# A change to a kernel

A Trainium2 kernel in raw Bass. Each change is traced through the code before it is run; then its result is given, and at the end why.

## The inputs

From the reference program:

~~~python
kernel_name = 'mk_flamingo_gated_d1_seqx_r4_957b65'
~~~

The reference program's inputs, by name, type and shape:

~~~text
x: float32 [4, 512, 512]
ctx_2048: float32 [4, 1601, 512]
g_xattn: float32 [1]
g_ffn: float32 [1]
L0_xattn_q_w: float32 [512, 512]
L0_xattn_q_b: float32 [512]
L0_xattn_k_w: float32 [512, 512]
L0_xattn_k_b: float32 [512]
L0_xattn_v_w: float32 [512, 512]
L0_xattn_v_b: float32 [512]
L0_xattn_k_img_w: float32 [512, 512]
L0_xattn_k_img_b: float32 [512]
L0_xattn_v_img_w: float32 [512, 512]
L0_xattn_v_img_b: float32 [512]
L0_xattn_o_w: float32 [512, 512]
L0_xattn_o_b: float32 [512]
L0_xattn_norm_q_w: float32 [512]
L0_xattn_norm_k_w: float32 [512]
L0_xattn_norm_k_img_w: float32 [512]
L0_ffn_w_gate: float32 [512, 8]
L0_ffn_w_gate_up: float32 [8, 512, 512]
L0_ffn_w_down: float32 [8, 256, 512]
L0_ffn_w_sh_gate_up: float32 [512, 2048]
L0_ffn_w_sh_down: float32 [1024, 512]
~~~

## The kernel

This version passes the check below. Parts that the changes do not touch are left out, as marked.

~~~python
import numpy as np
from contextlib import ExitStack
import concourse.bass as bass
from concourse import mybir
F32 = mybir.dt.float32
F32R = mybir.dt.float32r
U32 = mybir.dt.uint32
ACT = mybir.ActivationFunctionType
ALU = mybir.AluOpType
AX = mybir.AxisListType
NB = 4
D = 512
LQ = 512
NTXT, NIMG = 1344, 257
NK = NTXT + NIMG
NKP = NK + 1
NKT = 13
SCALE = 1.0 / float(np.sqrt(np.float32(32.0)))
NE = 8
class Queue:
    def __init__(self, eng, sem):
        self.eng, self.sem, self.n, self.seen = eng, sem, 0, {}
    def wait(self, *handles):
        for h in handles:
            if h is not None and self.seen.get(h[0].name, 0) < h[1]:
                self.eng.wait_ge(*h)
                self.seen[h[0].name] = h[1]
    def do(self, fn, *waits, mark=True):
        self.wait(*waits)
        ins = fn(self.eng)
        if mark:
            ins.then_inc(self.sem, 1)
            self.n += 1
            return (self.sem, self.n)
        return None
    def dma(self, slot, fn, *waits):
        self.wait(*waits)
        fn(self.eng).then_inc(slot.sem, 16)
        slot.n += 16
        return (slot.sem, slot.n)
class Slot:
    def __init__(self, sem):
        self.sem, self.n = sem, 0
class Banks:
    def __init__(self, banks):
        self.banks, self.at, self.readers = banks, 0, [[] for _ in banks]
    def take(self):
        i = self.at % len(self.banks)
        self.at += 1
        r, self.readers[i] = self.readers[i], []
        return self.banks[i], i, r
    def read_by(self, i, handle):
        self.readers[i].append(handle)
def flamingo_program(nc, ap):
    ctx = ExitStack()
    with ctx:
        def sem(name):
            return ctx.enter_context(nc.semaphore(name))
        PE, DVE, ACTQ, POOL, SP = (Queue(e, sem(n)) for e, n in (
            (nc.tensor, "c_pe"), (nc.vector, "c_dve"), (nc.scalar, "c_act"), (nc.gpsimd, "c_pool"), (nc.sync, "c_sp")))
        slots = []
        def slot(name):
            slots.append(Slot(sem(name)))
            return slots[-1]
        def sb(stack, name, shape, dt):
            return stack.enter_context(nc.sbuf_tensor(name, shape, dt))
        ps = ctx.enter_context(nc.psum_tensor("ps", [128, 8, 512], F32))
        KHd = nc.dram_tensor("KHd", (NB, D, NKP), F32).ap()
        KLd = nc.dram_tensor("KLd", (NB, D, NKP), F32).ap()
        Vd = nc.dram_tensor("Vd", (NB, NK, D), F32).ap()
        QHd = nc.dram_tensor("QHd", (NB, D, LQ), F32).ap()
        QLd = nc.dram_tensor("QLd", (NB, D, LQ), F32).ap()
        def barrier():
            h = [(q.sem, q.n) for q in (PE, DVE, ACTQ, POOL) if q.n] + [(s.sem, s.n) for s in slots if s.n]
            for q in (PE, DVE, ACTQ, POOL, SP):
                q.wait(*h)
        def three(out, ah, al, bh, bl, first, last, *waits):
            PE.do(lambda e: e.matmul(out, ah, bh, start=first, stop=False), *waits, mark=False)
            PE.do(lambda e: e.matmul(out, ah, bl, start=False, stop=False), mark=False)
            return PE.do(lambda e: e.matmul(out, al, bh, start=False, stop=last), mark=last)
        ident = sb(ctx, "ident", [128, 128], F32)
        acc = sb(ctx, "acc", [128, 16, D], F32)
        tg = sb(ctx, "tg", [128, 2], F32)
        gin = sb(ctx, "gin", [128, 2], F32)
        st3 = sb(ctx, "st3", [128, 16, 12], F32)
        h_st3 = {}
        s_c = slot("s_c")
        h_id = SP.dma(s_c, lambda e: e.dma_start(ident[:], ap["ident"]))
        SP.dma(s_c, lambda e: e.dma_start(gin[:, 0:1], ap["g_xattn"].partition_broadcast(128)))
        h_g = SP.dma(s_c, lambda e: e.dma_start(gin[:, 1:2], ap["g_ffn"].partition_broadcast(128)))
        h_id = h_g
        h_tg = ACTQ.do(lambda e: e.activation(tg[:], gin[:], ACT.Tanh), h_g)
        Kst = [sb(ctx, "Kst0", [128, 4, NKP], F32R)]
        Qst = [sb(ctx, "Qst0", [128, 4, LQ], F32R)]
        kflat = Kst[0][:].rearrange("p a b -> p (a b)")
        def in_kst0(at, k, n):
            return kflat[:, at:at + k * n].rearrange("p (k n) -> p k n", k=k)
        mp = sb(ctx, "mp", [128, 16, 4], F32)
        mx = sb(ctx, "mx", [128, 16, 2], F32)
        mn = sb(ctx, "mn", [128, 16, 4], F32R)
        mrow = sb(ctx, "mrow", [16, LQ], F32R)
        p1 = ExitStack()
        bias = sb(p1, "bias", [128, 8, D], F32)
        QB, QNW, KB, KNW, VB, KIB, KINW, VIB = range(8)
        Whs = sb(p1, "Whs", [128, 4, 4, D], F32R)
        Wls = sb(p1, "Wls", [128, 4, 4, D], F32R)
        WQ, WK, WV, WKI, WVI = range(5)
        Wh = [in_kst0(0, 4, D)] + [Whs[:, i] for i in range(4)]
        Wl = [in_kst0(2048, 4, D)] + [Wls[:, i] for i in range(4)]
# ... lines 110 to 121 left out
        bst = sb(p1, "bst", [128, 4, 6], F32)
        s_ob, s_ind = slot("s_ob"), slot("s_ind")
        s_b, s_x, s_x0, s_w = slot("s_b"), slot("s_x"), slot("s_x0"), slot("s_w")
        s_raw = [slot(f"s_raw{i}") for i in range(2)]
        s_st = [slot(f"s_st{i}") for i in range(2)]
        s_v = [slot(f"s_v{i}") for i in range(2)]
        xv = ap["x"].rearrange("b (t p) d -> p (b t) d", p=128)
        h_x = [SP.dma(s_x0, lambda e: e.dma_start(acc[:, 0:4, :], xv[:, 0:4, :]))]
        wsplit, wfree = {}, None
        def fetch_w(name):
            return SP.dma(s_w, lambda e: e.dma_start(wraw, ap[name].rearrange("(k p) o -> p k o", p=128)), wfree)
        def split_w(w, h):
            nonlocal wfree
            hh = ACTQ.do(lambda e: e.activation(Wh[w], wraw, ACT.Copy), h)
            wfree = DVE.do(lambda e: e.tensor_sub(Wl[w], wraw, Wh[w].bitcast(F32)), h, hh)
            wsplit[w] = (hh, wfree)
# ... lines 138 to 146 left out
        st_last = [None] * 8
        def rms_root(src, rows, row_wait):
            nonlocal nst
            r = nst % 8
            nst += 1
            a = ACTQ.do(lambda e: e.activation(junk[:rows], src, ACT.Square, accum_out=st[:rows, r, 0:1]),
                        row_wait, st_last[r], (ACTQ.sem, ACTQ.n))
            b_ = DVE.do(lambda e: e.tensor_scalar(st[:rows, r, 1:2], st[:rows, r, 0:1], 1.0 / D, 1e-6, ALU.mult, ALU.add), a)
            return r, ACTQ.do(lambda e: e.activation(st[:rows, r, 2:3], st[:rows, r, 1:2], ACT.Sqrt), b_)
        def rms_scale(src, rows, root, parts):
            r, c = root
            d = DVE.do(lambda e: e.reciprocal(st[:rows, r, 3:4], st[:rows, r, 2:3]), c)
            for p0, p1_, nw in parts:
                h = DVE.do(lambda e: e.scalar_tensor_tensor(src[p0:p1_], src[p0:p1_], st[p0:p1_, r, 3:4], bias[p0:p1_, nw, :], ALU.mult, ALU.mult), d)
            st_last[r] = h
            return h
        kf_free, vf_free = [None] * 4, [None] * 2
        st_free = [[] for _ in range(2)]
        nkf = nvf = 0
        def transposed(src, rows, src_wait, hi, lo, dst_waits, extra=False):
            bank, i, free = tr.take()
            for g in range(4):
                h = PE.do(lambda e, g=g: e.transpose(ps[:, bank, g * 128:g * 128 + rows], src[:, g * 128:g * 128 + 128], ident[:rows, :rows]),
                          src_wait, h_id, *free, mark=(g == 3))
            v = ps[:, bank, :].rearrange("p (g s) -> p g s", g=4)[:, :, 0:rows]
            a = ACTQ.do(lambda e: e.activation(hi, v, ACT.Copy), h, *dst_waits)
            d = DVE.do(lambda e: e.tensor_sub(lo, v, hi.bitcast(F32)), a, *dst_waits)
            tr.read_by(i, a)
            tr.read_by(i, d)
            return a, d, h
# ... lines 177 to 180 left out
        def finish_q(b, t, slot3, hnorm):
            s, c0 = (t // 2) % 2, 128 * (t % 2)
            a, d, ht = transposed(kf[:, slot3, :], 128, hnorm, sth[:, s, :, c0:c0 + 128], stl[:, s, :, c0:c0 + 128], st_free[s])
            kf_free[slot3] = ht
            q_done.extend([a, d])
            if t % 2:
                for src, dst in ((sth, QHd), (stl, QLd)):
                    st_free[s] = [SP.dma(s_st[s], lambda e, src=src, dst=dst: e.dma_start(
                        dst[b].rearrange("(k p) s -> p k s", p=128)[:, :, 256 * s:256 * s + 256], src[:, s, :, 0:256].bitcast(F32)), *q_done)]
                q_done.clear()
        h_ln = {}
        def ln_stats(b):
            for k in range(4 * b, 4 * b + 4):
                a = DVE.do(lambda e: e.bn_stats(bst[:, k % 4, :], acc[:, k, :]), h_x[b])
            for k in range(4 * b, 4 * b + 4):
                a = DVE.do(lambda e: e.bn_aggr(lnst[:, k, 0:2], bst[:, k % 4, :]), a)
            v = lnst[:, 4 * b:4 * b + 4, :]
            a = DVE.do(lambda e: e.tensor_scalar(v[:, :, 2], v[:, :, 1], 1e-5, None, ALU.add), a)
            c = ACTQ.do(lambda e: e.activation(v[:, :, 3], v[:, :, 2], ACT.Sqrt), a)
            h_ln[b] = DVE.do(lambda e: e.reciprocal(v[:, :, 2], v[:, :, 3]), c)
        h_xn, h_xT, roots, scaled, h_q1 = {}, {}, {}, {}, {}
        KF = {}
        for i in range(-2, 18):
# ... lines 204 to 216 left out
            if 0 <= k < 16:
                xs = k % 2
                bank, bi, free = mm.take()
                for kk in range(4):
                    hq = three(ps[:, bank, :], ch[:, xs, kk, 0:128], cl[:, xs, kk, 0:128], Wh[WQ][:, kk, :], Wl[WQ][:, kk, :],
                               kk == 0, kk == 3, *h_xT[k], *wsplit[WQ], *free)
                ch_free[xs] = hq
                s3 = KF[k] = nkf % 4
                nkf += 1
                h = DVE.do(lambda e: e.tensor_tensor(kf[:, s3, :], ps[:, bank, :], bias[:, QB, :], ALU.add), hq, h_bias, kf_free[s3])
                mm.read_by(bi, h)
                roots[k] = rms_root(kf[:, s3, :], 128, h)
# ... lines 229 to 231 left out
            k = i - 2
            if 0 <= k < 16:
                finish_q(k // 4, k % 4, KF[k], scaled[k])
            if i >= 0 and i % 3 == 0 and later_w:
                w_on_way = (later_w[0][0], fetch_w(later_w.pop(0)[1]))
            if i > 0 and i % 3 == 2 and w_on_way:
                split_w(*w_on_way)
                w_on_way = None
        s_k2 = [[slot(f"s_k2{i}{j}") for j in range(2)] for i in range(2)]
        s_q2 = [slot(f"s_q2{i}") for i in range(2)]
        s_v2 = [slot(f"s_v2{i}") for i in range(2)]
        s_m2 = [slot(f"s_m2{i}") for i in range(2)]
        s_c2 = slot("s_c2")
        NG = 4 * NB
        kst_free = [[] for _ in range(2)]
        qst_free = [[] for _ in range(2)]
        vg_free = [[] for _ in range(2)]
        h_k, h_q, h_v = {}, {}, {}
        def load_group(G, *waits):
            b, g, s = G // 4, G % 4, G % 2
            rows = slice(128 * g, 128 * g + 128)
            def head_rows(d):
                return d[b, rows, :].rearrange("(j p) s -> p j s", p=32)
            def load_k(jp):
                for p0, d in ((0, KHd), (32, KHd), (64, KLd)):
                    h_k[G, jp] = SP.dma(s_k2[s][jp], lambda e: e.dma_start(
                        Kst[s][p0:p0 + 32, 2 * jp:2 * jp + 2, :].bitcast(F32), head_rows(d)[:, 2 * jp:2 * jp + 2, :]), *kst_free[s], *waits)
            load_k(0)
            for p0, d in ((0, QHd), (32, QLd), (64, QHd)):
                h_q[G] = SP.dma(s_q2[s], lambda e: e.dma_start(Qst[s][p0:p0 + 32].bitcast(F32), head_rows(d)), *qst_free[s], *waits)
            load_k(1)
        def load_values(G):
            b, g, s = G // 4, G % 4, G % 2
            rows = slice(128 * g, 128 * g + 128)
            SP.dma(s_v2[s], lambda e: e.dma_start(
                Vg[s][:, 0:12, :], Vd[b, 0:1536, rows].rearrange("(t p) d -> p t d", p=128)), *vg_free[s])
            h_v[G] = SP.dma(s_v2[s], lambda e: e.dma_start(Vg[s][0:65, 12, :], Vd[b, 1536:NK, rows]))
        CH = [(0, 512), (512, 1024), (1024, NTXT), (NTXT, NKP)]
        mdone = {}
        def max_units(G):
            s = G % 2
            last = {}
            units = []
            for j in range(4):
                for qt in range(4):
                    for c, (c0, c1) in enumerate(CH):
                        def unit(qt=qt, j=j, c=c, c0=c0, c1=c1):
                            bank, i, free = ra.take()
                            h = PE.do(lambda e: e.matmul(ps[:, bank, 0:c1 - c0], Qst[s][0:96, j, 128 * qt:128 * qt + 128],
                                                         Kst[s][0:96, j, c0:c1], start=True, stop=True), h_k[G, j // 2], h_q[G], *free)
                            h = DVE.do(lambda e: e.reduce_max(mp[:, 4 * qt + j, c:c + 1], ps[:, bank, 0:c1 - c0], AX.X), h, last.get("mpfree"))
                            ra.read_by(i, h)
                            last["h"] = h
                            last["pe"] = (PE.sem, PE.n)
                        units.append(unit)
            hs = []
            def negated():
                a = DVE.do(lambda e: e.tensor_reduce(mx[:, :, 0], mp[:, :, 0:3], axis=AX.X, op=ALU.max), last["h"], mdone.get(("mn", G - 1)))
                b_ = DVE.do(lambda e: e.tensor_copy(mx[:, :, 1], mp[:, :, 3]), last["h"])
                for k in range(2):
                    c = DVE.do(lambda e, k=k: e.tensor_scalar(mn[:, :, 2 * k], mx[:, :, k], -1.0, None, ALU.mult), a, b_)
                    hs.append(DVE.do(lambda e, k=k: e.scalar_tensor_tensor(mn[:, :, 2 * k + 1], mx[:, :, k], -1.0, mn[:, :, 2 * k].bitcast(F32), ALU.mult, ALU.subtract), c))
            def rows_of_m():
                bank, i, free = ra.take()
                for qt in range(4):
                    h = PE.do(lambda e, qt=qt: e.transpose(ps[0:16, bank, 128 * qt:128 * qt + 128],
                                                           mn[:, 4 * qt:4 * qt + 4, :].bitcast(F32), ident[:]), *hs, *free, mark=(qt == 3))
                mdone[("mn", G)] = h
                h = DVE.do(lambda e: e.tensor_copy(mrow[:], ps[0:16, bank, :]), h, mdone.get(("row", G - 1)))
                ra.read_by(i, h)
                for j in range(4):
                    mdone[G] = SP.dma(s_m2[s], lambda e, j=j: e.dma_start(Qst[s][96:100, j, :].bitcast(F32), mrow[4 * j:4 * j + 4, :].bitcast(F32)), h, *qst_free[s])
                mdone[("row", G)] = mdone[G]
            return units, negated, rows_of_m
        raw_free = [[wfree], [wfree]]
        ctf = ap["ctxT"]
        k_pending = []
        nchunk = 0
        def finish_k(b, c, j, rows, s, s3, hnorm, last, width):
            c0 = 128 * j
            a, d, ht = transposed(kf[:rows, s3, :], rows, hnorm, sth[:, s, :, c0:c0 + rows], stl[:, s, :, c0:c0 + rows], st_free[s])
            kf_free[s3] = ht
            k_done.extend([a, d])
            if c == 6:
                for q, dst in ((ACTQ, sth), (DVE, stl)):
                    if q is ACTQ:
                        k_done.append(q.do(lambda e, dst=dst: e.activation(dst[:, s, :, rows:rows + 1], dst[:, s, :, rows - 1:rows].bitcast(F32), ACT.Copy), a))
                    else:
                        k_done.append(q.do(lambda e, dst=dst: e.tensor_copy(dst[:, s, :, rows:rows + 1], dst[:, s, :, rows - 1:rows].bitcast(F32)), d))
            if last:
                for src, dst in ((sth, KHd), (stl, KLd)):
                    st_free[s] = [SP.dma(s_st[s], lambda e, src=src, dst=dst: e.dma_start(
                        dst[b].rearrange("(k p) s -> p k s", p=128)[:, :, 256 * c:256 * c + width],
                        src[:, s, :, 0:width].bitcast(F32)), *k_done)]
                k_done.clear()
        k_done = []
        h_indk, hx = [], scaled[15]
        xflat = xn[96:100].rearrange("p a b -> p (a b)")
        for c0, c1 in ((0, NKP // 2), (NKP // 2, NKP)):
# ... lines 331 to 337 left out
        def load_chunk(n):
            (b, c), s = chunks[n], n % 2
            w = 256 if c < 6 else 65
            h_raw[n] = SP.dma(s_raw[s], lambda e: e.dma_start(
                raw[:, s, :, 0:w], ctf[b].rearrange("(k p) s -> p k s", p=128)[:, :, 256 * c:256 * c + w]), *raw_free[s])
        def split_chunk(n):
            (b, c), s = chunks[n], n % 2
            w = 256 if c < 6 else 65
            hh = ACTQ.do(lambda e: e.activation(ch[:, s, :, 0:w], raw[:, s, :, 0:w], ACT.Copy), h_raw[n], ch_free[s])
            hl = POOL.do(lambda e: e.tensor_tensor(cl[:, s, :, 0:w], raw[:, s, :, 0:w], ch[:, s, :, 0:w].bitcast(F32), ALU.subtract), h_raw[n], hh, ch_free[s])
            raw_free[s] = [hh, hl]
            h_split[n] = (hh, hl)
        h_xb = []
        obb = bias[:, QB, :]
        h_ob = SP.dma(s_ob, lambda e: e.dma_start(obb, ap["o_b"].partition_broadcast(128)), scaled[15])
        load_chunk(0)
        load_chunk(1)
        split_chunk(0)
        for b in range(NB):
            for c in range(7):
                n = 256 if c < 6 else 65
                s = nchunk % 2
                if (b, c) == (1, 1):
                    load_group(0, *[(q.sem, q.n) for q in s_st])
                    units0, negated0, rows0 = max_units(0)
                hh, hl = h_split[nchunk]
                if nchunk + 1 < len(chunks):
                    split_chunk(nchunk + 1)
                if nchunk + 2 < len(chunks):
                    load_chunk(nchunk + 2)
                nchunk += 1
                for j in range(2 if c < 6 else 1):
                    rows = 128 if c < 6 else 65
                    t = 2 * c + j
                    if t < 10:
                        parts = [(0, 128, WK, WV, KB, KNW, VB)]
                    elif t == 10:
                        parts = [(0, 64, WK, WV, KB, KNW, VB), (64, 128, WKI, WVI, KIB, KINW, VIB)]
                    else:
                        parts = [(0, rows, WKI, WVI, KIB, KINW, VIB)]
                    s3 = nkf % 4
                    nkf += 1
                    hk = []
                    for p0, p1_, wk, wv, kb, knw, vb in parts:
                        bank, i, free = mm.take()
                        for kk in range(4):
                            hm = three(ps[:rows, bank, :], ch[:, s, kk, 128 * j:128 * j + rows], cl[:, s, kk, 128 * j:128 * j + rows],
                                       Wh[wk][:, kk, :], Wl[wk][:, kk, :], kk == 0, kk == 3, hh, hl, *wsplit[wk], *free)
                        h = DVE.do(lambda e, s3=s3, bank=bank, p0=p0, p1_=p1_, kb=kb: e.tensor_tensor(
                            kf[p0:p1_, s3, :], ps[p0:p1_, bank, :], bias[p0:p1_, kb, :], ALU.add), hm, kf_free[s3])
                        mm.read_by(i, h)
                        hk.append(h)
# ... lines 390 to 394 left out
                    for p0, p1_, wk, wv, kb, knw, vb in parts:
                        bank, i, free = mm.take()
                        for kk in range(4):
                            hm = three(ps[:rows, bank, :], ch[:, s, kk, 128 * j:128 * j + rows], cl[:, s, kk, 128 * j:128 * j + rows],
                                       Wh[wv][:, kk, :], Wl[wv][:, kk, :], kk == 0, kk == 3, *wsplit[wv], *free)
                        h = DVE.do(lambda e, sv=sv, bank=bank, p0=p0, p1_=p1_, vb=vb: e.tensor_tensor(
                            vf[p0:p1_, sv, :], ps[p0:p1_, bank, :], bias[p0:p1_, vb, :], ALU.add), hm, vf_free[sv])
                        mm.read_by(i, h)
                    vf_free[sv] = SP.dma(s_v[sv], lambda e, b=b, t=t, rows=rows, sv=sv: e.dma_start(
                        Vd[b, 128 * t:128 * t + rows, :], vf[:rows, sv, :]), h)
                    ch_free[s] = hm
                    k_pending.append((b, c, j, rows, s, s3, hn, j == 1 or c == 6, n if c < 6 else 66))
                    if units0:
                        for _ in range(2):
                            units0.pop(0)()
                        if not units0:
                            negated0()
                            rows0_due = True
                    elif rows0_due:
                        rows0()
                        rows0_due = False
                    if t < 4:
                        k = 4 * b + t
                        h_xb.append(DVE.do(lambda e: e.scalar_tensor_tensor(acc[:, k, :], obb, tg[:, 0:1], acc[:, k, :], ALU.mult, ALU.add), h_ob, h_tg, *h_xn.values()))
        finish_k(*k_pending.pop())
        p1.close()
        barrier()
        p2 = ExitStack()
        Kst.append(sb(p2, "Kst1", [128, 4, NKP], F32R))
        Qst.append(sb(p2, "Qst1", [128, 4, LQ], F32R))
        Vg = [sb(p2, f"Vg{i}", [128, NKT, 128], F32) for i in range(2)]
        P = [sb(p2, f"P{i}", [128, 4, LQ], F32) for i in range(4)]
        sacc = sb(p2, "sacc", [128, 4, LQ], F32)
        aTh = sb(p2, "aTh", [128, 4, LQ], F32R)
        aTl = sb(p2, "aTl", [128, 4, LQ], F32R)
        Woh = sb(p2, "Woh", [128, 4, D], F32R)
        Wol = sb(p2, "Wol", [128, 4, D], F32R)
        woraw = P[1]
        rt = sb(p2, "rt", [128, D], F32)
        ot = sb(p2, "ot", [128, D], F32)
        oi = sb(p2, "oi", [128, D], F32)
        rr = sb(p2, "rr", [128, D], F32)
        pp = sb(p2, "pp", [128, D], F32)
        ones = sb(p2, "ones", [128, 32], F32)
        load_values(0)
        indf = P[0][96:100].rearrange("p a b -> p (a b)")[:, 0:NKP]
        SP.dma(s_c2, lambda e: e.dma_start(indf, ap["ind"]))
        h_wo = SP.dma(s_c2, lambda e: e.dma_start(woraw[:], ap["o_wT"].rearrange("(k p) o -> p k o", p=128)))
        h_ind = h_wo
        load_group(1)
        load_values(1)
        h_ones = DVE.do(lambda e: e.memset(ones[:], 1.0))
        for j in range(4):
            h = ACTQ.do(lambda e: e.activation(Kst[1][96:100, j, :], indf, ACT.Copy), h_ind)
        h_indk.append(h)
        a = ACTQ.do(lambda e: e.activation(Woh[:], woraw[:], ACT.Copy), h_wo)
        h_wos = DVE.do(lambda e: e.tensor_sub(Wol[:], woraw[:], Woh[:].bitcast(F32)), a)
        rb = Banks([2, 3, 4])
        ra.banks.append(5)
        ra.readers.append([])
        p_free = [[h_indk[1]], [h_wos], [], []]
        npt = 0
        o_free = []
        a_free = []
        ON_POOL = (0, 1, 2, 4, 5, 7, 8)
        shared = {"sacc": None, "ot": None, "o": [], "a": []}
        def project_tile(b, t, h6):
            k = 4 * b + t
            bank, i, free = ra.take()
            for kk in range(4):
                h = three(ps[:, bank, :], aTh[:, kk, 128 * t:128 * t + 128], aTl[:, kk, 128 * t:128 * t + 128],
                          Woh[:, kk, :], Wol[:, kk, :], kk == 0, kk == 3, *h6, h_wos, *free)
            d = DVE.do(lambda e: e.scalar_tensor_tensor(acc[:, k, :], ps[:, bank, :], tg[:, 0:1], acc[:, k, :], ALU.mult, ALU.add), h, h_xb[k])
            ra.read_by(i, d)
            d = DVE.do(lambda e: e.bn_stats(st3[:, k, 0:6], acc[:, k, :]), d)
            h_st3[k] = DVE.do(lambda e: e.bn_aggr(st3[:, k, 6:8], st3[:, k, 0:6]), d)
            shared["a"] = [h]
        def group(G):
            g, s = G % 4, G % 2
            pslot, hexp, at_end = {}, {}, {}
            h_sacc = [None]
            def scores(kt, j):
                m = 128 if kt < 12 else 65
                if j == 0:
                    pslot[kt], hexp[kt] = (NKT * G + kt) % 4, []
                    ACTQ.wait(*p_free[pslot[kt]])
                    p_free[pslot[kt]] = []
                pt = P[pslot[kt]]
                bank, i, free = rb.take()
                h = PE.do(lambda e: e.matmul(ps[:m, bank, :], Kst[s][0:100, j, 128 * kt:128 * kt + m], Qst[s][0:100, j, :],
                                             start=True, stop=True), h_k[G, j // 2], h_q[G], h_indk[s], mdone[G], *free)
                if kt == 12 and j == 3:
                    kst_free[s] = qst_free[s] = [h]
                h = ACTQ.do(lambda e: e.activation(pt[:m, j, :], ps[:m, bank, :], ACT.Exp, scale=SCALE), h)
                rb.read_by(i, h)
                hexp[kt].append(h)
            def heads(bank, w, pt, p0, p1_, first, last, *waits):
                for j in range(4):
                    h = PE.do(lambda e: e.matmul(ps[32 * j:32 * j + 32, bank, :], w(j), pt[p0:p1_, j, :], start=first, stop=last,
                                                 tile_position=(p0, 32 * j)), *waits, *(shared["o"] if first else []), mark=(j == 3))
                return h
            def weigh(kt, p0, p1_, first, last):
                h = heads(6, lambda j: Vg[s][p0:p1_, kt, 32 * j:32 * j + 32], P[pslot[kt]], p0, p1_, first, last, h_v[G], *hexp[kt])
                p_free[pslot[kt]].append(h)
                return h
            def total(kt, p0, p1_, first, last):
                h = heads(7, lambda j: ones[p0:p1_, :], P[pslot[kt]], p0, p1_, first, last, h_ones, *hexp[kt])
                p_free[pslot[kt]].append(h)
                return h
            def add_on_pool(kt):
                i = ON_POOL.index(kt)
                if i == 0:
                    return
                x = P[pslot[ON_POOL[0]]] if i == 1 else sacc
                w = hexp[ON_POOL[0]] if i == 1 else [h_sacc[0]]
                h = h_sacc[0] = POOL.do(lambda e: e.tensor_tensor(sacc[:], x[:], P[pslot[kt]][:], ALU.add), *w, *hexp[kt], shared["sacc"])
                for k in (kt, ON_POOL[0])[:2 if i == 1 else 1]:
                    p_free[pslot[k]].append(h)
            def pool_total():
                h = heads(7, lambda j: ones[:, :], sacc, 0, 128, False, True, h_sacc[0])
                shared["sacc"] = h
                h1 = ACTQ.do(lambda e: e.activation(ot[:], ps[:, 6, :], ACT.Copy), h, shared["ot"])
                h2 = ACTQ.do(lambda e: e.activation(rt[:], ps[:, 7, :], ACT.Copy), h, shared["ot"])
                shared["o"] = [h1, h2]
                at_end["txt"] = h2
            def end(h):
                h2 = at_end["txt"]
                h1 = DVE.do(lambda e: e.tensor_tensor(oi[:], ps[:, 6, :], rt[:], ALU.mult), h, h2, *shared.get("h6", []))
                h3 = DVE.do(lambda e: e.tensor_tensor(ot[:], ot[:], ps[:, 7, :], ALU.mult), h, h2)
                h4 = DVE.do(lambda e: e.tensor_tensor(pp[:], rt[:], ps[:, 7, :], ALU.mult), h, h2)
                shared["o"] = [h1, h3, h4]
                hr, out = [], []
                def inverse(c):
                    cs = slice(128 * c, 128 * c + 128)
                    hr.append(DVE.do(lambda e: e.reciprocal(rr[:, cs], pp[:, cs]), h4))
                def normalise():
                    hc = POOL.do(lambda e: e.tensor_tensor(oi[:], oi[:], ot[:], ALU.add), h1, h3)
                    hd = POOL.do(lambda e: e.tensor_tensor(oi[:], oi[:], rr[:], ALU.mult), hc, hr[-1])
                    shared["ot"] = hd
                    out.append(hd)
                def split():
                    he = ACTQ.do(lambda e: e.activation(aTh[:, g, :], oi[:], ACT.Copy), out[0], *shared["a"])
                    hf = POOL.do(lambda e: e.tensor_tensor(aTl[:, g, :], oi[:], aTh[:, g, :].bitcast(F32), ALU.subtract), he, *shared["a"])
                    shared["h6"] = [he, hf]
                later[2] += [lambda: inverse(0)]
                later[3] += [lambda: inverse(1)]
                later[4] += [lambda: inverse(2)]
                later[5] += [lambda: inverse(3), normalise]
                later[7] += [split]
                if g == 3:
                    for t in range(4):
                        later[8 + t // 2] += [lambda t=t: project_tile(G // 4, t, shared["h6"])]
            return scores, weigh, total, add_on_pool, pool_total, end
        later = [[] for _ in range(NKT)]
        units = []
        UST, UEND = 2, 12
        for step in range(NKT * NG + 2):
            G, kt = divmod(step, NKT)
            if kt == 0 and G < NG:
                cur = group(G)
                if G + 1 < NG:
                    units, negated, rows = max_units(G + 1)
            quota = -(-len(units) // (UEND - kt)) if UST <= kt < UEND else 0
            slots_left = 7
            def unit():
                nonlocal quota, slots_left
                n = -(-quota // slots_left)
                slots_left -= 1
                quota -= n
                for _ in range(n):
                    units.pop(0)()
                    if not units:
                        negated()
            if step >= 2:
                pG, pk = divmod(step - 2, NKT)
                if pk == 0:
                    past = cur
                _, weigh, total, add_on_pool, pool_total, end = past
            if G < NG:
                scores = cur[0]
                scores(kt, 0)
                unit()
                scores(kt, 1)
                unit()
            if step >= 2:
                if pk < 10:
                    weigh(pk, 0, 128, pk == 0, False)
                    if pk == 9:
                        weigh(10, 0, 64, False, True)
                elif pk == 10:
                    weigh(10, 64, 128, True, False)
# ... lines 586 to 589 left out
            unit()
            if G < NG:
                scores(kt, 2)
                unit()
                scores(kt, 3)
                unit()
                if kt - 1 in ON_POOL:
                    cur[3](kt - 1)
            if step >= 2:
                if pk < 10 and pk not in ON_POOL:
                    total(pk, 0, 128, pk == 3, False)
                if pk == 9:
                    total(10, 0, 64, False, False)
                    pool_total()
                if pk == 10:
                    total(10, 64, 128, True, False)
                if pk == 11:
                    total(11, 0, 128, False, False)
                if pk == 12:
                    h = total(12, 0, 65, False, True)
                    vg_free[pG % 2] = [h]
                    end(h)
                    if pG + 2 < NG:
                        load_values(pG + 2)
            unit()
            while G < NG and later[kt]:
                later[kt].pop(0)()
            unit()
            if kt == 12 and G + 2 < NG:
                load_group(G + 2)
        for x in later:
            while x:
                x.pop(0)()
        p2.close()
        barrier()
        p3 = ExitStack()
        xTh = sb(p3, "xTh", [128, 4, 2048], F32R)
        xTl = sb(p3, "xTl", [128, 4, 2048], F32R)
        gur = [sb(p3, f"gur{i}", [128, 4, 512], F32) for i in range(1)]
        dnr = [sb(p3, f"dnr{i}", [128, 2, 512], F32) for i in range(1)]
        guh = [in_kst0(0, 4, 512), sb(p3, "guh1", [128, 4, 512], F32R)]
        gul = [in_kst0(2048, 4, 512), sb(p3, "gul1", [128, 4, 512], F32R)]
        dnh = [in_kst0(4096, 2, 512), sb(p3, "dnh1", [128, 2, 512], F32R)]
        dnl = [in_kst0(5120, 2, 512), sb(p3, "dnl1", [128, 2, 512], F32R)]
        ah = [Qst[0][:, 0:2, :], Qst[0][:, 2:4, :]]
        al = [sb(p3, f"al{i}", [128, 2, 512], F32R) for i in range(2)]
        sg = sb(p3, "sg", [128, 2, 512], F32)
# ... lines 637 to 653 left out
        NX = 12
# ... lines 655 to 676 left out
        ORDER = [8, 9, 10, 11] + list(range(NE))
# ... lines 678 to 683 left out
        def normed(k):
            xs = k % 2
            h_xn3[k] = DVE.do(lambda e: e.tensor_scalar(xn3[:, xs, :], acc[:, k, :], st3[:, k, 6:7], st3[:, k, 10:11], ALU.subtract, ALU.mult), h_rs, xn3_free[xs])
# ... lines 687 to 703 left out
        def route(tb):
            bank, i, free = up3.take()
            for kk in range(4):
                h = three(ps[0:NE, bank, :], gth[:, kk, :], gtl[:, kk, :], xTh[:, kk, 512 * tb:512 * tb + 512], xTl[:, kk, 512 * tb:512 * tb + 512],
                          kk == 0, kk == 3, *h_xt[4 * tb + 3], h_gts, *free)
            d = DVE.do(lambda e: e.tensor_copy(lrow[:, tb, :], ps[0:NE, bank, :]), h)
            up3.read_by(i, d)
            return d
        def logits_across(tb, d):
            for t in range(4):
                k = 4 * tb + t
                h_lg.append(PE.do(lambda e: e.transpose(ps[:, 7, NE * k:NE * k + NE], lrow[:, tb, 128 * t:128 * t + 128], ident[0:NE, 0:NE]), d))
# ... lines 716 to 734 left out
        for i, b_ in ((1, 0), (2, 1)):
# ... lines 736 to 800 left out
        down(*pend)
        SP.wait((s_out.sem, s_out.n))
        for s in slots:
            SP.wait((s.sem, s.n))
        p3.close()
def kernel(**inputs):
    import concourse.bacc as _bacc
    from concourse.bass_utils import run_bass_kernel_spmd as _run
    def X(n):
        return np.asarray(inputs[n])
# ... lines 811 to 828 left out
    for name, a in arrays.items():
        a = np.ascontiguousarray(a)
        ins["in_" + name] = a
        ap[name] = nc.dram_tensor("in_" + name, a.shape, mybir.dt.from_np(a.dtype), kind="ExternalInput").ap()
    ap["out"] = nc.dram_tensor("out_0", (NB, LQ, D), F32, kind="ExternalOutput").ap()
# ... lines 834 to 837 left out
~~~

## The check

Each version is built for the chip and then run in the instruction-level simulator with its race detector on. The run must end, and the outputs must be finite and agree with the reference within bounds. A version can fail by a data race, a semaphore race, a deadlock, NaN or inf, wrong values, a read of memory that it has not written, or a refusal by the build. The simulator fills memory that was never written with NaN and refuses most reads of bytes that still belong to an earlier tile.

## Change 1, to the kernel above

~~~diff
--- before.py
+++ after.py
@@ -97,7 +97,7 @@
             return kflat[:, at:at + k * n].rearrange("p (k n) -> p k n", k=k)
         mp = sb(ctx, "mp", [128, 16, 4], F32)
         mx = sb(ctx, "mx", [128, 16, 2], F32)
-        mn = sb(ctx, "mn", [128, 16, 4], F32R)
+        mn = sb(ctx, "mn", [128, 4, 4, 4], F32R)
         mrow = sb(ctx, "mrow", [16, LQ], F32R)
         p1 = ExitStack()
         bias = sb(p1, "bias", [128, 8, D], F32)
@@ -238,28 +238,26 @@
                 split_w(*w_on_way)
                 w_on_way = None
         s_k2 = [[slot(f"s_k2{i}{j}") for j in range(2)] for i in range(2)]
-        s_q2 = [slot(f"s_q2{i}") for i in range(2)]
+        s_q2 = [slot(f"s_q2{i}") for i in range(3)]
         s_v2 = [slot(f"s_v2{i}") for i in range(2)]
         s_m2 = [slot(f"s_m2{i}") for i in range(2)]
         s_c2 = slot("s_c2")
         NG = 4 * NB
-        kst_free = [[] for _ in range(2)]
-        qst_free = [[] for _ in range(2)]
+        kst_free = [[[], []] for _ in range(2)]
+        qst_free = [[] for _ in range(3)]
         vg_free = [[] for _ in range(2)]
         h_k, h_q, h_v = {}, {}, {}
-        def load_group(G, *waits):
-            b, g, s = G // 4, G % 4, G % 2
-            rows = slice(128 * g, 128 * g + 128)
-            def head_rows(d):
-                return d[b, rows, :].rearrange("(j p) s -> p j s", p=32)
-            def load_k(jp):
-                for p0, d in ((0, KHd), (32, KHd), (64, KLd)):
-                    h_k[G, jp] = SP.dma(s_k2[s][jp], lambda e: e.dma_start(
-                        Kst[s][p0:p0 + 32, 2 * jp:2 * jp + 2, :].bitcast(F32), head_rows(d)[:, 2 * jp:2 * jp + 2, :]), *kst_free[s], *waits)
-            load_k(0)
+        KPART = [(0, 1280), (1280, NKP)]
+        def head_rows(d, G):
+            return d[G // 4, 128 * (G % 4):128 * (G % 4) + 128, :].rearrange("(j p) s -> p j s", p=32)
+        def load_keys(G, part, *waits):
+            s, (c0, c1) = G % 2, KPART[part]
+            for p0, d in ((0, KHd), (32, KHd), (64, KLd)):
+                h_k[G, part] = SP.dma(s_k2[s][part], lambda e: e.dma_start(
+                    Kst[s][p0:p0 + 32, :, c0:c1].bitcast(F32), head_rows(d, G)[:, :, c0:c1]), *kst_free[s][part], *waits)
+        def load_queries(G, *waits):
             for p0, d in ((0, QHd), (32, QLd), (64, QHd)):
-                h_q[G] = SP.dma(s_q2[s], lambda e: e.dma_start(Qst[s][p0:p0 + 32].bitcast(F32), head_rows(d)), *qst_free[s], *waits)
-            load_k(1)
+                h_q[G] = SP.dma(s_q2[G % 3], lambda e: e.dma_start(Qst[G % 3][p0:p0 + 32].bitcast(F32), head_rows(d, G)), *qst_free[G % 3], *waits)
         def load_values(G):
             b, g, s = G // 4, G % 4, G % 2
             rows = slice(128 * g, 128 * g + 128)
@@ -272,13 +270,13 @@
             s = G % 2
             last = {}
             units = []
-            for j in range(4):
-                for qt in range(4):
-                    for c, (c0, c1) in enumerate(CH):
+            for c, (c0, c1) in enumerate(CH):
+                for j in range(4):
+                    for qt in range(4):
                         def unit(qt=qt, j=j, c=c, c0=c0, c1=c1):
                             bank, i, free = ra.take()
-                            h = PE.do(lambda e: e.matmul(ps[:, bank, 0:c1 - c0], Qst[s][0:96, j, 128 * qt:128 * qt + 128],
-                                                         Kst[s][0:96, j, c0:c1], start=True, stop=True), h_k[G, j // 2], h_q[G], *free)
+                            h = PE.do(lambda e: e.matmul(ps[:, bank, 0:c1 - c0], Qst[G % 3][0:96, j, 128 * qt:128 * qt + 128],
+                                                         Kst[s][0:96, j, c0:c1], start=True, stop=True), h_k[G, int(c > 1)], h_q[G], *free)
                             h = DVE.do(lambda e: e.reduce_max(mp[:, 4 * qt + j, c:c + 1], ps[:, bank, 0:c1 - c0], AX.X), h, last.get("mpfree"))
                             ra.read_by(i, h)
                             last["h"] = h
@@ -289,18 +287,18 @@
                 a = DVE.do(lambda e: e.tensor_reduce(mx[:, :, 0], mp[:, :, 0:3], axis=AX.X, op=ALU.max), last["h"], mdone.get(("mn", G - 1)))
                 b_ = DVE.do(lambda e: e.tensor_copy(mx[:, :, 1], mp[:, :, 3]), last["h"])
                 for k in range(2):
-                    c = DVE.do(lambda e, k=k: e.tensor_scalar(mn[:, :, 2 * k], mx[:, :, k], -1.0, None, ALU.mult), a, b_)
-                    hs.append(DVE.do(lambda e, k=k: e.scalar_tensor_tensor(mn[:, :, 2 * k + 1], mx[:, :, k], -1.0, mn[:, :, 2 * k].bitcast(F32), ALU.mult, ALU.subtract), c))
+                    m = mx[:, :, k].rearrange("p (q j) -> p q j", q=4)
+                    c = DVE.do(lambda e: e.tensor_scalar(mn[:, :, 2 * k, :], m, -1.0, None, ALU.mult), a, b_)
+                    hs.append(DVE.do(lambda e: e.scalar_tensor_tensor(mn[:, :, 2 * k + 1, :], m, -1.0, mn[:, :, 2 * k, :].bitcast(F32), ALU.mult, ALU.subtract), c))
             def rows_of_m():
                 bank, i, free = ra.take()
                 for qt in range(4):
                     h = PE.do(lambda e, qt=qt: e.transpose(ps[0:16, bank, 128 * qt:128 * qt + 128],
-                                                           mn[:, 4 * qt:4 * qt + 4, :].bitcast(F32), ident[:]), *hs, *free, mark=(qt == 3))
+                                                           mn[:, qt].rearrange("p k j -> p (k j)").bitcast(F32), ident[:]), *hs, *free, mark=(qt == 3))
                 mdone[("mn", G)] = h
                 h = DVE.do(lambda e: e.tensor_copy(mrow[:], ps[0:16, bank, :]), h, mdone.get(("row", G - 1)))
                 ra.read_by(i, h)
-                for j in range(4):
-                    mdone[G] = SP.dma(s_m2[s], lambda e, j=j: e.dma_start(Qst[s][96:100, j, :].bitcast(F32), mrow[4 * j:4 * j + 4, :].bitcast(F32)), h, *qst_free[s])
+                mdone[G] = SP.dma(s_m2[s], lambda e: e.dma_start(Qst[G % 3][96:100].bitcast(F32), mrow[:].bitcast(F32)), h, *qst_free[G % 3])
                 mdone[("row", G)] = mdone[G]
             return units, negated, rows_of_m
         raw_free = [[wfree], [wfree]]
@@ -358,7 +356,10 @@
                 n = 256 if c < 6 else 65
                 s = nchunk % 2
                 if (b, c) == (1, 1):
-                    load_group(0, *[(q.sem, q.n) for q in s_st])
+                    stored = [(q.sem, q.n) for q in s_st]
+                    load_keys(0, 0, *stored)
+                    load_queries(0, *stored)
+                    load_keys(0, 1, *stored)
                     units0, negated0, rows0 = max_units(0)
                 hh, hl = h_split[nchunk]
                 if nchunk + 1 < len(chunks):
@@ -421,7 +422,7 @@
         barrier()
         p2 = ExitStack()
         Kst.append(sb(p2, "Kst1", [128, 4, NKP], F32R))
-        Qst.append(sb(p2, "Qst1", [128, 4, LQ], F32R))
+        Qst += [sb(p2, f"Qst{i}", [128, 4, LQ], F32R) for i in (1, 2)]
         Vg = [sb(p2, f"Vg{i}", [128, NKT, 128], F32) for i in range(2)]
         P = [sb(p2, f"P{i}", [128, 4, LQ], F32) for i in range(4)]
         sacc = sb(p2, "sacc", [128, 4, LQ], F32)
@@ -430,18 +431,19 @@
         Woh = sb(p2, "Woh", [128, 4, D], F32R)
         Wol = sb(p2, "Wol", [128, 4, D], F32R)
         woraw = P[1]
-        rt = sb(p2, "rt", [128, D], F32)
-        ot = sb(p2, "ot", [128, D], F32)
+        rt2 = sb(p2, "rt", [128, 2, D], F32)
+        ot2 = sb(p2, "ot", [128, 2, D], F32)
         oi = sb(p2, "oi", [128, D], F32)
-        rr = sb(p2, "rr", [128, D], F32)
-        pp = sb(p2, "pp", [128, D], F32)
         ones = sb(p2, "ones", [128, 32], F32)
         load_values(0)
         indf = P[0][96:100].rearrange("p a b -> p (a b)")[:, 0:NKP]
         SP.dma(s_c2, lambda e: e.dma_start(indf, ap["ind"]))
         h_wo = SP.dma(s_c2, lambda e: e.dma_start(woraw[:], ap["o_wT"].rearrange("(k p) o -> p k o", p=128)))
         h_ind = h_wo
-        load_group(1)
+        load_keys(1, 0)
+        load_queries(1)
+        load_keys(1, 1)
+        load_queries(2)
         load_values(1)
         h_ones = DVE.do(lambda e: e.memset(ones[:], 1.0))
         for j in range(4):
@@ -472,6 +474,7 @@
         def group(G):
             g, s = G % 4, G % 2
             pslot, hexp, at_end = {}, {}, {}
+            ot, rt = ot2[:, G % 2, :], rt2[:, G % 2, :]
             h_sacc = [None]
             def scores(kt, j):
                 m = 128 if kt < 12 else 65
@@ -481,10 +484,12 @@
                     p_free[pslot[kt]] = []
                 pt = P[pslot[kt]]
                 bank, i, free = rb.take()
-                h = PE.do(lambda e: e.matmul(ps[:m, bank, :], Kst[s][0:100, j, 128 * kt:128 * kt + m], Qst[s][0:100, j, :],
-                                             start=True, stop=True), h_k[G, j // 2], h_q[G], h_indk[s], mdone[G], *free)
-                if kt == 12 and j == 3:
-                    kst_free[s] = qst_free[s] = [h]
+                h = PE.do(lambda e: e.matmul(ps[:m, bank, :], Kst[s][0:100, j, 128 * kt:128 * kt + m], Qst[G % 3][0:100, j, :],
+                                             start=True, stop=True), h_k[G, int(kt > 9)], h_q[G], h_indk[s], mdone[G], *free)
+                if kt == 9:
+                    kst_free[s][0] = [h]
+                if kt == 12:
+                    kst_free[s][1] = qst_free[G % 3] = [h]
                 h = ACTQ.do(lambda e: e.activation(pt[:m, j, :], ps[:m, bank, :], ACT.Exp, scale=SCALE), h)
                 rb.read_by(i, h)
                 hexp[kt].append(h)
@@ -513,48 +518,47 @@
             def pool_total():
                 h = heads(7, lambda j: ones[:, :], sacc, 0, 128, False, True, h_sacc[0])
                 shared["sacc"] = h
-                h1 = ACTQ.do(lambda e: e.activation(ot[:], ps[:, 6, :], ACT.Copy), h, shared["ot"])
-                h2 = ACTQ.do(lambda e: e.activation(rt[:], ps[:, 7, :], ACT.Copy), h, shared["ot"])
+                h1 = ACTQ.do(lambda e: e.activation(ot, ps[:, 6, :], ACT.Copy), h, shared.get(("ot", G - 2)))
+                h2 = ACTQ.do(lambda e: e.activation(rt, ps[:, 7, :], ACT.Copy), h, shared.get(("ot", G - 2)))
                 shared["o"] = [h1, h2]
                 at_end["txt"] = h2
             def end(h):
                 h2 = at_end["txt"]
-                h1 = DVE.do(lambda e: e.tensor_tensor(oi[:], ps[:, 6, :], rt[:], ALU.mult), h, h2, *shared.get("h6", []))
-                h3 = DVE.do(lambda e: e.tensor_tensor(ot[:], ot[:], ps[:, 7, :], ALU.mult), h, h2)
-                h4 = DVE.do(lambda e: e.tensor_tensor(pp[:], rt[:], ps[:, 7, :], ALU.mult), h, h2)
+                h1 = DVE.do(lambda e: e.tensor_tensor(oi[:], ps[:, 6, :], rt, ALU.mult), h, h2, *shared.get("h6", []))
+                h3 = DVE.do(lambda e: e.tensor_tensor(ot, ot, ps[:, 7, :], ALU.mult), h, h2)
+                h4 = DVE.do(lambda e: e.tensor_tensor(rt, rt, ps[:, 7, :], ALU.mult), h1)
                 shared["o"] = [h1, h3, h4]
                 hr, out = [], []
                 def inverse(c):
                     cs = slice(128 * c, 128 * c + 128)
-                    hr.append(DVE.do(lambda e: e.reciprocal(rr[:, cs], pp[:, cs]), h4))
+                    hr.append(DVE.do(lambda e: e.reciprocal(rt[:, cs], rt[:, cs]), h4))
                 def normalise():
-                    hc = POOL.do(lambda e: e.tensor_tensor(oi[:], oi[:], ot[:], ALU.add), h1, h3)
-                    hd = POOL.do(lambda e: e.tensor_tensor(oi[:], oi[:], rr[:], ALU.mult), hc, hr[-1])
-                    shared["ot"] = hd
+                    hc = POOL.do(lambda e: e.tensor_tensor(oi[:], oi[:], ot, ALU.add), h1, h3)
+                    hd = POOL.do(lambda e: e.tensor_tensor(oi[:], oi[:], rt, ALU.mult), hc, hr[-1])
+                    shared["ot", G] = hd
                     out.append(hd)
                 def split():
                     he = ACTQ.do(lambda e: e.activation(aTh[:, g, :], oi[:], ACT.Copy), out[0], *shared["a"])
                     hf = POOL.do(lambda e: e.tensor_tensor(aTl[:, g, :], oi[:], aTh[:, g, :].bitcast(F32), ALU.subtract), he, *shared["a"])
                     shared["h6"] = [he, hf]
-                later[2] += [lambda: inverse(0)]
-                later[3] += [lambda: inverse(1)]
-                later[4] += [lambda: inverse(2)]
-                later[5] += [lambda: inverse(3), normalise]
-                later[7] += [split]
+                base = NKT * (G + 1)
+                later[base + 11] += [lambda c=c: inverse(c) for c in range(4)]
+                later[base + 12] += [normalise]
+                later[base + 13] += [split]
                 if g == 3:
                     for t in range(4):
-                        later[8 + t // 2] += [lambda t=t: project_tile(G // 4, t, shared["h6"])]
+                        later[base + 14 + t // 2] += [lambda t=t: project_tile(G // 4, t, shared["h6"])]
             return scores, weigh, total, add_on_pool, pool_total, end
-        later = [[] for _ in range(NKT)]
+        later = [[] for _ in range(NKT * (NG + 2) + 4)]
         units = []
-        UST, UEND = 2, 12
+        UST, UEND = 0, 11
         for step in range(NKT * NG + 2):
             G, kt = divmod(step, NKT)
             if kt == 0 and G < NG:
                 cur = group(G)
                 if G + 1 < NG:
                     units, negated, rows = max_units(G + 1)
-            quota = -(-len(units) // (UEND - kt)) if UST <= kt < UEND else 0
+            quota = -(-len(units) // (UEND - kt)) if (UST if G else 3) <= kt < UEND else 0
             slots_left = 7
             def unit():
                 nonlocal quota, slots_left
@@ -612,14 +616,18 @@
                     if pG + 2 < NG:
                         load_values(pG + 2)
             unit()
-            while G < NG and later[kt]:
-                later[kt].pop(0)()
+            while later[step]:
+                later[step].pop(0)()
             unit()
+            if kt == 10 and G + 2 < NG:
+                load_keys(G + 2, 0)
             if kt == 12 and G + 2 < NG:
-                load_group(G + 2)
-        for x in later:
-            while x:
-                x.pop(0)()
+                load_keys(G + 2, 1)
+                if G + 3 < NG:
+                    load_queries(G + 3)
+        for work in later:
+            for fn in work:
+                fn()
         p2.close()
         barrier()
         p3 = ExitStack()
~~~

### Trace

1. Hunks in order.
- `mn` goes from [128,16,4] to [128,4,4,4]. Size is unchanged.
- `s_q2` and `qst_free` go to three entries, and `kst_free` becomes two lists per slot. `load_group` splits into `load_keys` (columns 0:1280 and 1280:1602) and `load_queries` (slot G % 3).
- `max_units` iterates c outermost, with `Qst[G % 3]` and `h_k[G, int(c > 1)]`.
- `negated` and `rows_of_m` use the (q, k, j) layout, and four DMAs into rows 96:100 become one.
- The phase-1 call at (1,1) is split.
- `Qst2` is added, `rt2` and `ot2` get two slots, and `rr` and `pp` are gone.
- `scores` records free handles at kt 9 and kt 12.
- `end` multiplies and inverts in place in `rt`; `later` is indexed by absolute step.
- `UST, UEND` become 0 and 11, and loads are issued at kt 10 and kt 12.

2. Does phase 2 still fit? Outer tensors: ident 512, acc 32768, tg and gin 16, st3 768, Kst0 25632, Qst0 8192, mp 256, mx 128, mn 256, mrow 2048, giving 70576 bytes. Phase 2: Kst1 25632, Qst1 and Qst2 16384, Vg 13312, P 32768, sacc 8192, aTh and aTl 16384, Woh and Wol 16384, rt2 and ot2 8192, oi 2048, ones 128, giving 139424. The total is 210000. The Trainium skill's SBUF page gives about 208 KiB usable, which leaves about 2,800. Padding `tg` and `gin` to 32 bytes costs 48. The old sum was 201808. Lines 110 to 121 are left out; a further outer tensor there cannot be excluded, but the neighbouring tensors belong to p1.

3. Does the new `mn` order still put the right value on the right partition? `mx[:, :, k]` is indexed 4*qt+j, and "(q j)" with q=4 recovers that. Writes go to `mn[:, :, 2 * k, :]` and `2 * k + 1`, each [128,4,4]. `mn[:, qt]` flattened as (k j) is contiguous, 16 values, so transposed row 4k+j holds component k of head j. The destination `Qst[G % 3][96:100]` walks partition k, then j, then 512 columns, which is exactly mrow row 4k+j. The previous version put row 4j+k at partition 96+k, so the meaning agrees.

4. Is that DMA legal? The source is [16,512] and the destination [4,4,512], both 8192 elements. Each side takes partitions from dim 0 only, so the skill's rule on SBUF-side patterns holds. Whether the builder compares shapes rather than element counts is not shown, so a small risk remains.

5. Do key parts cover their readers? c=0 and c=1 end at 1024 and wait for part 0. c=2 reads 1024:1344 and spans both parts; it waits for `h_k[G, 1]`, and the tensor queue has already waited for part 0 in the sixteen c=0 units. In `scores`, kt=9 reads 1152:1280, the last of part 0, and kt=10 starts at 1280 with `int(kt > 9)` equal to 1.

6. Can an early load overwrite keys in use? `load_keys(G + 2, 0)` at kt 10 waits for `kst_free[s][0]`, the last kt=9 score (j=3). Matmuls complete in order, so every earlier reader is done, including the max units of G run during G-1. Scores 10 to 12 read columns from 1280, and rows 96:100 are outside the DMA. Part 1 waits for the kt=12, j=3 score. Pass.

7. Query slots: group 0 loads in phase 1; 1 and 2 load after the barrier. At kt 12 of G=0, `load_queries(3)` targets slot 0 and waits for `qst_free[0]` from G=0. At G=12 it loads 15; at G=13 the guard stops it. Max units of G+1 start at kt 0 of G, and their queries were issued at kt 12 of G-2 and their keys at kt 10 and 12 of G-1. The row DMA for G waits for the same slot's free handle. Phase 1 touches only `Qst[0]`.

8. Could semaphore values be met by a later load? Each key part has its own semaphore, 48 per load. The next increment on `s_k2[s][0]` follows a tensor handle issued after the wait for the earlier 48-multiple. `s_q2[G % 3]` is alike. `s_m2[s]` now adds 16 once per group; the next use comes after a transpose that follows scores which waited for it.

9. Max pass timing: for G=0, kt=3 gives ceil(64/8)=8 units; for later G, kt=0 gives ceil(64/11)=6. Kt=10 takes the remainder, and the seven `unit()` calls use the quota exactly. `negated()` therefore runs by kt 10. The call of `rows` lies in lines 586 to 589, unseen; it previously had to follow kt 11, so it finds `hs` filled. The next group's first `reduce_max` overwrites `mp` after the `mrow` copy, which waited for a transpose that waited for `hs`; the old reads are ordered.

10. `rt` in place: h1 reads `rt` after h and h2. h4 overwrites `rt` after waiting for h1. Each `inverse` waits for h4, and `normalise` waits for `hr[-1]`, whose count includes all four chunks. All three PSUM products have one PSUM input and one SBUF input. `shared["o"]` still contains all three bank readers, h1, h3 and h4.

11. Can `rt` or `ot` be overwritten while pending? `end(G)` runs at step base+1, inverses at base+11, `normalise` at base+12. `pool_total(G+1)` also runs at base+11, before the inverses, but writes the other slot. It waits for `("ot", G-1)`, set at base-1. That hd waited for hc, so both Pool reads of that slot are finished. For G=0 and 1 the key is absent, `wait` skips None, and the slots are fresh.

12. `oi` has one slot: is it overwritten before `split`? `split` for G runs at base+13 and sets `h6`; `end(G+1)` runs at base+14 and waits for both handles. The order holds by one step.

13. Projection: G=3 has base 52, so split is at step 65 and tiles at 66 and 67, with G=3's `h6`. The next `aTh` writer is split of G=4 at 78, waiting for `shared["a"]`, the last tile. Projections and units share `ra`, whose readers are carried by `take`.

14. Tail: `later` has 13*18+4 = 238 entries. G=15 has base 208, so the highest index is 223. The loop ends at step 209, where `end(15)` runs; split of 14 ran at 208. Popped lists are empty, and the flush runs 219 to 223 in order. Phase 3 follows a barrier.

15. Deadlock: each wait names a handle already created, so program order is a valid completion order. SP's kt-10 load waits only for kt-9 scores before the row DMA. No cycle forms.

16. Weighing: no ordering fault is found. The riskiest new access is the part-0 key load beside running scores 10 to 12, closed by `kst_free[s][0] = [h]` at kt 9 with the split at 1280. Residual risks are the unequal DMA shapes and the margin of about 2,800 bytes. The forecast is a pass.

Verdict before the run: it passes the check (chance of passing: 85 in 100).

### Result

The version passed the check.

## Why change 1 passed

A near version read memory that it had not written, or went out of bounds:

~~~text
RuntimeError: Attempt to read data for sbuf tensor aTh (id: 42) accessed memory that's potentially conflicting with
  - cl (line 66, 
~~~

From that version to this one:

~~~diff
--- before.py
+++ after.py
@@ -542,12 +542,13 @@
                     hf = POOL.do(lambda e: e.tensor_tensor(aTl[:, g, :], oi[:], aTh[:, g, :].bitcast(F32), ALU.subtract), he, *shared["a"])
                     shared["h6"] = [he, hf]
-                later[11] += [lambda c=c: inverse(c) for c in range(4)]
-                later[12] += [normalise]
-                later[0] += [split]
+                base = NKT * (G + 1)
+                later[base + 11] += [lambda c=c: inverse(c) for c in range(4)]
+                later[base + 12] += [normalise]
+                later[base + 13] += [split]
                 if g == 3:
                     for t in range(4):
-                        later[1 + t // 2] += [lambda t=t: project_tile(G // 4, t, shared["h6"])]
+                        later[base + 14 + t // 2] += [lambda t=t: project_tile(G // 4, t, shared["h6"])]
             return scores, weigh, total, add_on_pool, pool_total, end
-        later = [[] for _ in range(NKT)]
+        later = [[] for _ in range(NKT * (NG + 2) + 4)]
         units = []
         UST, UEND = 0, 11
@@ -616,6 +617,6 @@
                         load_values(pG + 2)
             unit()
-            while later[kt]:
-                later[kt].pop(0)()
+            while later[step]:
+                later[step].pop(0)()
             unit()
             if kt == 10 and G + 2 < NG:
@@ -625,7 +626,7 @@
                 if G + 3 < NG:
                     load_queries(G + 3)
-        for kt in (*range(2, NKT), 0, 1, 2):
-            while later[kt]:
-                later[kt].pop(0)()
+        for work in later:
+            for fn in work:
+                fn()
         p2.close()
         barrier()
~~~

The easiest place to break is the delayed tail of each group. `project_tile` reads all four `aTh` blocks, and block 3 gets its first bytes only from `split` of G=3. `end(G)` runs at step `base + 1`, which is kt 1 of the next group. This version queues by absolute step: `later[base + 13] += [split]`, then `later[base + 14 + t // 2]` for the tiles. For G=3 that is step 65, then 66 and 67, so `shared["h6"]` read inside the tile holds the handles of G=3.

The near version indexed by kt. At step 53, `end(3)` appended tiles 0 and 1 to `later[1]`, and `while later[kt]` at kt 1 popped them in that same step. `split` sat in `later[0]` until step 65. The tiles read `aTh[:, 3]` before any write, with the older handles of G=2. Those bytes last belonged to the phase-1 tensor `cl`. The message names `aTh` against `cl`; that the reader is a tile-0 matmul of `project_tile` is likely, since the message is cut.

The rule is from the message and the check: most reads of bytes still belonging to an earlier tensor are refused.

The trace in hindsight. The forecast was right. Step 13 decided it: split at 65, tiles at 66 and 67, next `aTh` write at 78. Step 13 did not ask what an index by kt would have done, but its numbers exclude that fault. The recount gives 210000 bytes with about 2,800 left, 238 entries, highest index 223 and flush 219 to 223.

Step 9 rested on left-out lines for the call of `rows`, and step 2 on left-out allocations. The pass settles three doubts for build and simulator: the unequal DMA shapes of step 4, the space margin, and the place of `rows`. Nothing was run on a chip.

To carry over. When deferred work is queued by position in a loop, find the step that appends each item and the step that pops it. An item appended to the current position before that trip's pop runs in the same trip, ahead of a producer queued for a later trip.
